# A change to a kernel

A Trainium2 kernel in raw Bass. Each change is traced through the code before it is run; then its result is given, and at the end why.

## The inputs

From the reference program:

~~~python
kernel_name = 'mk_gnn_resnorm_d2_gnn_r8_237d4e'
~~~

The reference program's inputs, by name, type and shape:

~~~text
x: float32 [6250, 128]
src: int32 [100000]
dst: int32 [100000]
edge_attr_3: float32 [100000, 3]
edge_weight: float32 [100000]
L0_gnn_W_lin: float32 [128, 128]
L0_gnn_Wf1: float32 [50, 128]
L0_gnn_bf1: float32 [128]
L0_gnn_Wf2: float32 [128, 128]
L0_gnn_bf2: float32 [128]
L0_gnn_Wm1: float32 [128, 128]
L0_gnn_bm1: float32 [128]
L0_gnn_Wm2: float32 [128, 128]
L0_gnn_bm2: float32 [128]
L1_gnn_W_up0: float32 [32, 32]
L1_gnn_W_up1: float32 [32, 32]
L1_gnn_mlp_w0: float32 [8, 64]
L1_gnn_mlp_b0: float32 [64]
L1_gnn_mlp_w1: float32 [64, 64]
L1_gnn_mlp_b1: float32 [64]
L1_gnn_mlp_w2: float32 [64, 128]
L1_gnn_mlp_b2: float32 [128]
L1_gnn_W_out0: float32 [64, 32]
L1_gnn_W_out1: float32 [64, 32]
~~~

## The kernel

This version passes the check below. Parts that the changes do not touch are left out, as marked.

~~~python
from contextlib import ExitStack
import math
import numpy as np
import concourse.bass as bass
from concourse import mybir
F32 = mybir.dt.float32
BF16 = mybir.dt.bfloat16
I32 = mybir.dt.int32
I16 = mybir.dt.int16
ALU = mybir.AluOpType
ACT = mybir.ActivationFunctionType
AXES = mybir.AxisListType
P = 128
HALF_CHUNKS = 4
HALF = HALF_CHUNKS * P
SLOTS = 4
PAIR = 2 * HALF
WINDOW = 128
UNIT_TILES = 4
WIDE = 4
LN_EPS = 1e-5
EXP_CAP = 40.0
RADIAL, CUTOFF = 50, 5.0
BESSEL = 8
MUL = 32
HIDDEN = 64
AVG_DEGREE = 16.0
SPREAD = 64
ROWS = RADIAL + BESSEL
FAR = 8.0
def padded_edges(edges):
    return -(-edges // (SLOTS * HALF)) * SLOTS * HALF
def pad_receiver(nodes):
    return -(-nodes // P) * P
class Counter:
    def __init__(self, eng=None, it=0):
        self.eng, self.it, self.known = eng, it, {}
    def value(self, scale, offset):
        if self.eng is None:
            return offset
        if (scale, offset) not in self.known:
            self.known[scale, offset] = self.eng.snap(self.it * scale + offset)
        return self.known[scale, offset]
class Half:
    def __init__(self, rel, count, counter=None):
        self.rel, self.count, self.counter = rel, count, counter or Counter()
        self.slot, self.pair_slot, self.parity = rel % SLOTS, rel // 2 % 2, rel % 2
    def real(self):
        return self.counter.eng is not None or 0 <= self.rel < self.count
    def before(self, k):
        return Half(self.rel - k, self.count, self.counter)
    def number(self, scale=1, plus=0):
        return self.counter.value(SLOTS * scale, self.rel * scale + plus)
    def upto(self, back=0):
        return self.counter.value(SLOTS, self.rel + 1 - back)
    def pair_upto(self, back=0):
        return self.counter.value(SLOTS // 2, self.rel // 2 + 1 - back)
    def pair(self):
        return self.counter.value(SLOTS // 2, self.rel // 2)
    def uses(self, scale, back=0):
        return self.counter.value(scale, (self.rel // SLOTS + 1 - back) * scale)
def wait(eng, sem, value):
    if not isinstance(value, int) or value > 0:
        eng.wait_ge(sem, value)
def all_halves(iterations, step, behind):
    count = iterations * SLOTS
    for n in range(count + behind):
        step(Half(n, count))
def for_halves(eng, iterations, step, behind, alone=()):
    count = iterations * SLOTS
    written = sorted(set(range(min(2, iterations))) | set(alone))
    for n, here in enumerate(written):
        for i in range(here * SLOTS, (here + 1) * SLOTS):
            step(Half(i, count))
        end = (written + [iterations])[n + 1]
        if end > here + 1:
            with eng.Fori(here + 1, end) as it:
                counter = Counter(eng, it)
                for s in range(SLOTS):
                    step(Half(s, count, counter))
    for n in range(count, count + behind):
        step(Half(n, count))
class Unit:
    def __init__(self, rel, tiles, rows, counter=None):
        self.rel, self.tiles, self.rows, self.counter = rel, tiles, rows, counter or Counter()
        self.slot, self.wide_slot = rel % 2, rel % WIDE
        self.cols = tiles * P if rows == P else rows
    def upto(self, back=0):
        return self.counter.value(WIDE, self.rel + 1 - back)
    def uses(self, scale):
        return self.counter.value(scale, (self.rel // WIDE + 1) * scale)
    def tile(self, scale=1, plus=0):
        return self.counter.value(WIDE * UNIT_TILES * scale, self.rel * UNIT_TILES * scale + plus)
def fixed_unit(number, nodes):
    if number < 0 or number * UNIT_TILES * P >= nodes:
        return None
    left = nodes - number * UNIT_TILES * P
    tiles = min(UNIT_TILES, -(-left // P))
    assert tiles == 1 or left >= tiles * P
    return Unit(number, tiles, min(P, left))
def for_units(eng, nodes, step, behind):
    whole = nodes // (UNIT_TILES * P) // WIDE
    units = -(-nodes // (UNIT_TILES * P))
    peeled = min(1, whole)
    for n in range(WIDE * peeled):
        step(lambda k: fixed_unit(n - k, nodes))
    if whole > peeled:
        with eng.Fori(peeled, whole) as it:
            counter = Counter(eng, it)
            for s in range(WIDE):
                step(lambda k: Unit(s - k, UNIT_TILES, P, counter))
    for n in range(WIDE * whole, units + behind):
        step(lambda k: fixed_unit(n - k, nodes))
def each_unit(eng, nodes, step):
    def own(back):
        if back(0) is not None:
            step(back(0))
    for_units(eng, nodes, own, 0)
def complete_after(edges, nodes, halves):
    whole = nodes // (UNIT_TILES * P)
    ends = [edges / HALF * math.sqrt((u + 1) * UNIT_TILES * P / nodes) for u in range(whole)]
    return [min(2 * math.ceil((e + 1.5) / 2), halves) for e in ends] + [halves]
def build(nc, x, src, dst, edge_attr, edge_weight, W_lin, Wf1, bf1, Wf2, bf2, Wm1, bm1, Wm2, bm2,
          W_up0, W_up1, mlp_w0, mlp_b0, mlp_w1, mlp_b1, mlp_w2, mlp_b2, W_out0, W_out1, out, ctx):
    nodes, chans = x.shape
    edges = src.shape[0]
    iterations = edges // (SLOTS * HALF)
    halves = iterations * SLOTS
    chunks = halves * HALF_CHUNKS
    pairs = halves // 2
    pair_chunks = PAIR // P
    tiles = -(-nodes // P)
    last_unit = -(-nodes // (UNIT_TILES * P)) - 1
    units = [fixed_unit(u, nodes) for u in range(last_unit + 1)]
    complete = complete_after(edges, nodes, halves)
    early = [u for u in units if complete[u.rel] < halves]
    late = units[len(early):]
    assert len(early) >= 2 and len(late) == 2
    width = tiles * P + P
    all_windows = width // WINDOW
    assert chans == P and pairs <= P and all_windows % 2 == 0
    def sb(name, shape, dt=F32):
        return ctx.enter_context(nc.sbuf_tensor(name, shape, dt))
    def sem(name):
        return ctx.enter_context(nc.semaphore(name))
    def sems(name, n):
        return [sem(f"{name}{i}") for i in range(n)]
    h_dram = nc.dram_tensor("h_table", (nodes, P), F32).ap()
    v_dram = nc.dram_tensor("up_table", (nodes, P), F32).ap()
    near_dram = nc.dram_tensor("near_lengths", (halves, HALF), F32).ap()
    emb_dram = nc.dram_tensor("radial_embedding", (pairs, 2 * BESSEL, HALF), F32).ap()
    x_sb = sb("x_sb", [P, tiles, P])
    sums = sb("sums", [P, 2, width])
    scratch = sums[:, 1, :]
    windows_iota = sb("windows_iota", [P, all_windows * WINDOW], I16)
    iota = sb("iota", [P, WINDOW])
    ident = sb("ident", [P, P])
    ones = sb("ones", [P, 1])
    ones_bf = sb("ones_bf", [3, P], BF16)
    eps = sb("eps", [P, 1])
    exp_scale = sb("exp_scale", [P, 1])
    exp_bias = sb("exp_bias", [P, 1])
    is_radial, is_bessel = sb("is_radial", [P, 1]), sb("is_bessel", [P, 1])
    half_const = sb("half_const", [P, 1])
    W_lin_sb, W_linT = sb("W_lin_sb", [P, P]), sb("W_linT", [P, P])
    Wf1_sb = sb("Wf1_sb", [SPREAD + RADIAL, P])
    Wf2_sb, Wm1_sb, Wm2_sb = (sb(n, [P, P]) for n in ("Wf2_sb", "Wm1_sb", "Wm2_sb"))
    W_up_sb, W_outA, W_outB = (sb(n, [P, P]) for n in ("W_up_sb", "W_outA", "W_outB"))
    W_out_in = sb("W_out_in", [P, 2, MUL])
    w0_sb = sb("w0_sb", [2 * BESSEL, P])
    w1_sb = sb("w1_sb", [P, P])
    w2_sb = sb("w2_sb", [P, P])
    cols = sb("cols", [P, 6])
    bf1_c, bf1_s, bm1_c, bm1_s, b0_c, b1_c = (cols[:, i:i + 1] for i in range(6))
    brow = sb("brow", [1, 3, P])
    brest = sb("brest", [1, 3, P])
    bparts = sb("bparts", [1, 3, 3 * P], BF16)
    bias3 = sb("bias3", [3, 3, P], BF16)
    neg_centers = sb("neg_centers", [P, 1])
    dst_f = sb("dst_f", [pairs, PAIR])
    fits_row = sb("fits_row", [pairs, 1])
    sorted_flag = sb("sorted_flag", [1, 1], I32)
    senders = sb("senders", [P, pairs, pair_chunks], I32)
    dstT = sb("dstT", [P, pairs, pair_chunks])
    relT = sb("relT", [P, pairs, pair_chunks])
    dirT = sb("dirT", [P, pairs, pair_chunks, 3])
    bases = sb("bases", [1, halves], I32)
    wt_space = sb("wt_space", [P, PAIR])
    wt_rows = wt_space[0:pairs, :]
    all_chunks = pairs * pair_chunks
    attr = scratch[0:pairs, 0:3 * PAIR]
    squares = scratch[:, 3 * PAIR:3 * PAIR + 3 * all_chunks]
    norm = wt_space[:, 0:all_chunks]
    assert 3 * PAIR + 3 * all_chunks <= width
    sent = sb("sent", [P, SLOTS, HALF_CHUNKS, P])
    basis = sb("basis", [P, 2, HALF])
    soft = sb("soft", [P, 2, HALF])
    hid = sb("hid", [P, 2, HALF])
    src_i = sb("src_i", [pairs, PAIR], I32)
    dst_i = sb("dst_i", [pairs, PAIR], I32)
    msg = sb("msg", [P, 2, HALF_CHUNKS, 2 * P + MUL])
    dots = sb("dots", [P, 2, HALF_CHUNKS, 3, MUL])
    dot = sb("dot", [P, 2, HALF_CHUNKS, MUL])
    onehot = sb("onehot", [P, 2, HALF_CHUNKS, WINDOW])
    emb_in = sb("emb_in", [2 * BESSEL, 2, HALF])
    h1 = sb("h1", [P, 2, HALF])
    h2 = sb("h2", [P, 2, HALF])
    msg_flat = msg[:, :, :, :].rearrange("p a b c -> p (a b c)")
    src_f, rel2 = msg_flat[0:pairs, 0:PAIR], msg_flat[0:pairs, PAIR:2 * PAIR]
    rel_f = rel2.rearrange("g (a b) -> g a b", b=HALF)
    def rows_of(like):
        return like[0:pairs, :, :].rearrange("p a b -> p (a b)")
    fits, beyond = rows_of(soft), rows_of(hid)
    unit_in = sb("unit_in", [P, WIDE, UNIT_TILES, P])
    unit_T = sb("unit_T", [P, 2, UNIT_TILES * P])
    unit_soft = [unit_in[:, q].rearrange("p t c -> p (t c)") for q in range(2)]
    unit_hid = [unit_in[:, 2 + q].rearrange("p t c -> p (t c)") for q in range(2)]
    rows_out = [h[:, q, :].rearrange("p (t c) -> p t c", c=P) for h in (h1, h2) for q in range(2)]
    stats = sb("stats", [P, 2, UNIT_TILES, 6])
    mean_var = sb("mean_var", [P, len(units), UNIT_TILES, 2])
    inverse = sb("inverse", [P, len(units), UNIT_TILES])
    inverse_all = sb("inverse_all", [P, len(units), UNIT_TILES])
    lowest = sb("lowest", [P, 1])
    bank = [ctx.enter_context(nc.psum_tensor(f"bank{i}", [P, HALF], F32)) for i in range(8)]
# ... lines 225 to 237 left out
    d_wlin, d_weights, d_bias = sem("d_wlin"), sem("d_weights"), sem("d_bias")
    d_x, d_bases, d_up = sems("d_x", len(units)), sem("d_bases"), sem("d_up")
    d_bparts = sem("d_bparts")
    s_blocks = sem("s_blocks")
# ... lines 242 to 252 left out
    def unit_sems(phase):
        by_dma = {"stored": sems(f"{phase}_stored", WIDE)}
        return by_dma | {k: sem(f"{phase}_{k}") for k in
                         ("turned", "copied", "product", "ready")}
    def dense_sems(phase):
        return {k: sem(f"{phase}_{k}") for k in
                ("first", "capped", "soft_e", "soft_l", "hidden", "second", "stats", "moments",
                 "log", "inverse", "saved", "normed", "turned", "copied", "product")}
    def norm_sems(phase):
        return {k: sem(f"{phase}_{k}") for k in
                ("second", "stats", "moments", "log", "inverse", "saved")}
    table0 = unit_sems("tab0")
    dense0, dense0_any = dense_sems("den0"), dense_sems("any0")
    dense1, dense1_any = norm_sems("den1"), norm_sems("any1")
    s_rows, s_done = sem("s_rows"), sem("s_done")
    def edge_sems(layer):
        by_dma = {"r_in": sems(f"L{layer}_r_in", 2), "landed": sems(f"L{layer}_landed", SLOTS)}
        own = (("squared", "basis", "capped", "exped", "logged", "soft"),
               ("act1", "filt2", "act2", "dots", "scaled", "dot", "ways"))[layer]
        return by_dma | {k: sem(f"L{layer}_{k}") for k in
                         ("filt1", "filt", "msg", "window", "added") + own}
    L0, L1 = edge_sems(0), edge_sems(1)
    every = [{k: sems(f"every{n}_{k}", 2) for k in ("onehot", "window", "added")} for n in range(2)]
    def stores_of(slot):
        return 16 * (last_unit // WIDE + (slot <= last_unit % WIDE))
    def ways_at(h):
        return h.rel - 8 if h.counter.eng is None and 8 <= h.rel < 8 + 14 else None
    def early_at(n):
        return next((u for u in early if complete[u.rel] == n), None)
    def row_tile(u, t):
        return x_sb[0:u.rows, u.rel * UNIT_TILES + t, :]
    def unit_cols(u):
        return slice(u.rel * UNIT_TILES * P, u.rel * UNIT_TILES * P + u.cols)
    def table_rows(u):
        first = u.rel * UNIT_TILES * P
        return sums[0:u.rows, 1, first:first + u.tiles * P].rearrange("p (t c) -> p t c", c=P)
    dir_columns = dirT[:, :, :, :].rearrange("p g j c -> p (g j c)")
    block = ctx.enter_context(nc.Block())
    def at(start, size):
        return slice(start, start + size) if isinstance(start, int) else bass.ds(start, size)
    def by_chunk(tile_T, h):
        columns = tile_T[:, :, :].rearrange("p a b -> p (a b)")
        return columns[:, at(h.number(HALF_CHUNKS), HALF_CHUNKS)]
    @block.gpsimd
    def _(pool):
# ... lines 298 to 303 left out
        def constant(ins):
            made[0] += 1
            ins.then_inc(s_const, 1)
            pool.wait_ge(s_const, made[0])
# ... lines 308 to 335 left out
        def table_stored(sm):
            for s in range(WIDE):
                pool.wait_ge(sm["stored"][s], stores_of(s))
        def gather(sm, table):
            for n in range(halves):
                if n >= SLOTS:
                    pool.wait_ge(sm["msg"], n - SLOTS + 1)
# ... lines 343 to 351 left out
        gather(L0, h_dram)
        pool.wait_ge(s_table, 16 * len(units))
        gather(L1, v_dram)
    @block.sync
    def _(sp):
        sp.dma_start(W_lin_sb[:], W_lin).then_inc(d_wlin, 16)
        def load_features(u):
            rows = x[unit_cols(u), :]
            sp.dma_start(x_sb[0:u.rows, u.rel * UNIT_TILES:u.rel * UNIT_TILES + u.tiles, :],
                         rows.rearrange("(t p) c -> p t c", p=u.rows)).then_inc(d_x[u.rel], 16)
            if u.rel == 1:
                sp.dma_start(src_i[:], src.rearrange("(g e) -> g e", e=PAIR))\
                    .then_inc(d_rows[0], 16)
        def store_table(sm, table, u):
            wait(sp, sm["ready"], u.upto())
            rows = table[unit_cols(u), :]
            sp.dma_start(rows.rearrange("(t p) c -> p t c", p=u.rows),
                         rows_out[u.wide_slot][0:u.rows, 0:u.tiles, :])\
                .then_inc(sm["stored"][u.wide_slot], 16)
        for u in units:
            load_features(u)
        for u in units:
            store_table(table0, h_dram, u)
            if u.rel == len(units) - 3:
                sp.wait_ge(s_near, 1)
                sp.dma_start(near_dram.rearrange("(g a) e -> g (a e)", a=2), wt_rows)\
# ... lines 378 to 429 left out
        def load_embedding(h):
            if h.parity:
                return
            g = h.pair_slot
            wait(sp, L1["filt1"], h.pair_upto(2))
            sp.dma_start(emb_in[:, g, :],
                         emb_dram[at(h.pair(), 1), :, :].rearrange("a k e -> (a k) e"))\
                .then_inc(L1["r_in"][g], 16)
        def store_units(some, ready, table, rows_of_unit, sem):
            for u in some:
                sp.wait_ge(ready, u.rel + 1)
                rows = table[unit_cols(u), :]
                sp.dma_start(rows.rearrange("(t p) c -> p t c", p=u.rows), rows_of_unit(u))\
                    .then_inc(sem, 16)
        def out_rows(u):
            return x_sb[0:u.rows, u.rel * UNIT_TILES:u.rel * UNIT_TILES + u.tiles, :]
        for s in range(2):
            sp.wait_ge(d_emb[s], 32 * iterations)
        for n in range(SLOTS):
            load_embedding(Half(n, halves))
        store_units(units, s_rows, v_dram, table_rows, s_table)
        for n in range(SLOTS, halves):
            load_embedding(Half(n, halves))
        store_units(units, s_done, out, out_rows, s_out)
        sp.wait_ge(s_out, 16 * len(units))
    @block.scalar
    def _(act):
# ... lines 457 to 462 left out
        def copy_turned(sm, u):
            wait(act, sm["turned"], u.upto())
            wait(act, sm["product"], u.upto(2))
            a.activation(unit_T[:, u.slot, 0:u.cols], bank[u.slot][:, 0:u.cols], ACT.Copy)\
                .then_inc(sm["copied"], 1)
        def copy_product(sm, u):
            wait(act, sm["product"], u.upto())
            wait(act, sm["stored"][u.wide_slot], u.rel // WIDE * 16)
            a.activation(rows_out[u.wide_slot][0:u.rows, 0:u.tiles, :],
                         quads[2 + u.slot][0:u.rows, 0:u.tiles, :], ACT.Copy)\
                .then_inc(sm["ready"], 1)
        for n in range(len(units) + 2):
            if n < len(units):
                copy_turned(table0, units[n])
            if n >= 2:
                copy_product(table0, units[n - 2])
        a.preload_act_table_set("natural_log_exp_and_others")
        def number_windows():
            for q in range(2):
                a.activation(numbers[q], iota[:, :], ACT.Copy).then_inc(s_numbers, 1)
        act.wait_ge(s_const, 8)
        number_windows()
        def unit_soft_log(sm, u):
            wait(act, sm["capped"], u.upto())
            tile_ = unit_soft[u.slot][:, 0:u.cols]
            a.activation(tile_, tile_, ACT.Exp).then_inc(sm["soft_e"], 1)
            wait(act, sm["soft_e"], u.upto())
            a.activation(tile_, tile_, ACT.Ln, scale=0.5, bias=half_const[:, :])\
                .then_inc(sm["soft_l"], 1)
        def root(sm, u):
            rows, q = slice(0, u.rows), slice(0, u.tiles)
            wait(act, sm["moments"], u.upto())
            a.activation(inverse[rows, u.rel, q], mean_var[rows, u.rel, q, 1], ACT.Ln,
                         bias=eps[rows, :]).then_inc(sm["log"], 1)
            wait(act, sm["log"], u.upto())
            a.activation(inverse[rows, u.rel, q], inverse[rows, u.rel, q], ACT.Exp, scale=-0.5)\
                .then_inc(sm["inverse"], 1)
        def all_roots(sm):
            act.wait_ge(sm["moments"], len(units))
            a.activation(inverse_all[:, :, :], mean_var[:, :, :, 1], ACT.Ln, bias=eps[:, :])\
                .then_inc(sm["log"], 1)
            act.wait_ge(sm["log"], 1)
            a.activation(inverse_all[:, :, :], inverse_all[:, :, :], ACT.Exp, scale=-0.5)\
                .then_inc(sm["inverse"], 1)
        def make_basis(h):
            g = h.pair_slot
            used = slice(0, SPREAD + ROWS)
            rows = basis[used, g, :]
            wait(act, L0["r_in"][g], h.uses(64))
            a.activation(rows, rows, ACT.Square, bias=neg_centers[used, :])\
                .then_inc(L0["squared"], 1)
            wait(act, L0["squared"], h.pair_upto())
            a.activation(rows, rows, ACT.Exp, scale=exp_scale[used, :], bias=exp_bias[used, :])\
                .then_inc(L0["basis"], 1)
        def soft_log(sm, parity, n, cols_n, use):
            wait(act, sm["capped"], use)
            tile_ = soft[:, parity, 0:cols_n]
            a.activation(tile_, tile_, ACT.Exp).then_inc(sm[n[0]], 1)
            wait(act, sm[n[0]], use)
            a.activation(tile_, tile_, ACT.Ln, scale=0.5, bias=half_const[:, :])\
                .then_inc(sm[n[1]], 1)
        def layer0(h):
            if h.parity == 0 and h.real():
                make_basis(h)
            b = h.before(2)
            if b.real():
                soft_log(L0, b.parity, ("exped", "logged"), HALF, b.upto())
            if h.rel == 0:
                act.dma_start(attr, edge_attr.rearrange("(g e) c -> g (e c)", e=PAIR))\
                    .then_inc(d_rows[3], 16)
            if ways_at(h) == 7:
                act.wait_ge(s_ways_copied, 6)
                a.activation(squares, dir_columns, ACT.Square).then_inc(s_norm, 1)
            if ways_at(h) == 9:
                act.wait_ge(s_norm, 2)
                a.activation(norm, norm, ACT.Sqrt).then_inc(s_norm, 1)
                a.preload_act_table_set("natural_log_exp_and_others")
            u = early_at(h.rel - 9)
            if u is not None:
                unit_soft_log(dense0, u)
            u = early_at(h.rel - 11)
            if u is not None:
                root(dense0, u)
        act.wait_ge(s_weights, 1)
        all_halves(iterations, layer0, 4)
        for u in late:
            unit_soft_log(dense0, u)
        for u in late:
            root(dense0, u)
        for u in units:
            unit_soft_log(dense0_any, u)
        all_roots(dense0_any)
        a.preload_act_table_set("silu_and_others")
        def layer1(h):
            if h.parity == 0 and h.real():
                g = h.pair_slot
                wait(act, L1["filt1"], h.pair_upto())
                wait(act, L1["filt2"], h.pair_upto(2))
                a.activation(h1[:, g, :], bank[0][:], ACT.Silu, bias=b0_c).then_inc(L1["act1"], 1)
            if h.parity == 1:
                b = h.before(1)
                if b.real():
                    g = b.pair_slot
                    wait(act, L1["filt2"], b.pair_upto())
                    wait(act, L1["filt"], b.upto(3))
                    a.activation(h2[:, g, :], bank[1][:], ACT.Silu, bias=b1_c)\
                        .then_inc(L1["act2"], 1)
            u = early_at(h.rel - 8)
            if u is not None:
                wait(act, dense1["moments"], u.upto())
                a.preload_act_table_set("natural_log_exp_and_others")
                root(dense1, u)
                a.preload_act_table_set("silu_and_others")
        all_halves(iterations, layer1, 1)
        a.preload_act_table_set("natural_log_exp_and_others")
        for u in late:
            root(dense1, u)
        all_roots(dense1_any)
    @block.tensor
    def _(pe):
        t_ = nc.tensor
        pe.wait_ge(s_ident, 1)
        pe.wait_ge(d_wlin, 16)
        t_.transpose(bank[6][:, 0:P], W_lin_sb[:], ident[:]).then_inc(s_wT, 1)
        turns = [0]
        def turn_rows(rows):
            if turns[0] >= 2:
                pe.wait_ge(s_turned, turns[0] - 1)
            for j, r in enumerate(rows):
                last = t_.transpose(quads[6 + turns[0] % 2][:, j, 0:pairs], r,
                                    ident[0:pairs, 0:pairs])
            last.then_inc(s_turn, 1)
            turns[0] += 1
        def turn_all(tile_rows):
            for j in range(0, pair_chunks, 4):
                turn_rows([tile_rows[:, (j + i) * P:(j + i + 1) * P] for i in range(4)])
        pe.wait_ge(s_wTc, 1)
        def turn_unit(sm, u):
            pe.wait_ge(d_x[u.rel], 16)
            wait(pe, sm["copied"], u.upto(2))
            for t in range(u.tiles):
                last = t_.transpose(bank[u.slot][:, t * P:t * P + u.rows], row_tile(u, t),
                                    ident[0:u.rows, 0:u.rows])
            last.then_inc(sm["turned"], 1)
        def product_unit(sm, u, weight):
            wait(pe, sm["copied"], u.upto())
            wait(pe, sm["ready"], u.upto(2))
            for t in range(u.tiles):
                last = t_.matmul(quads[2 + u.slot][0:u.rows, t, :],
                                 unit_T[:, u.slot, t * P:t * P + u.rows], weight[:],
                                 start=True, stop=True)
            last.then_inc(sm["product"], 1)
        for u in units:
            turn_unit(table0, u)
            if u.rel >= 1:
                product_unit(table0, units[u.rel - 1], W_linT)
            if u.rel == 6:
                pe.wait_ge(s_dve, 1)
                turn_all(src_f)
        product_unit(table0, units[-1], W_linT)
        pe.wait_ge(s_dve, 3)
        turn_all(rel2)
        pe.wait_ge(s_fits, 1)
        pe.wait_ge(s_const, 1)
        pe.wait_ge(s_turned, 4)
        t_.matmul(bank[6][0:1, 0:1], fits_row[:], ones[0:pairs, :], start=True, stop=True)\
            .then_inc(s_flag, 1)
        def turn_ways(part):
            c, first = part // 2, part % 2 * 4
            if part == 0:
                pe.wait_ge(d_rows[3], 16)
            wait(pe, s_ways_copied, part)
            for j in range(first, first + 4):
                last = t_.transpose(quads[3][:, j - first, 0:pairs],
                                    attr[:, j * P * 3 + c:((j + 1) * P - 1) * 3 + c + 1:3],
                                    ident[0:pairs, 0:pairs])
            last.then_inc(s_ways_turned, 1)
        def products(out_bank, n_tiles, rows, lhs, weight, which):
            for j in range(n_tiles):
                t_.matmul(out_bank[0:rows, j, :], lhs(j), weight, start=(j == 0), stop=False,
                          skip_group_check=True)
            return t_.matmul(out_bank[0:rows, 0:n_tiles, :], ones_bf[:, 0:rows],
                             bias3[:, which:which + 1, :].broadcast_to([3, n_tiles, P]),
                             start=False, stop=True, skip_group_check=True)
# ... lines 647 to 674 left out
        def after(h, k):
            return Half(h.rel + k, h.count, h.counter)
# ... lines 677 to 690 left out
        def filter0(h):
            p = h.parity
            b = h.before(1)
            wait(pe, L0["msg"], b.upto())
            wait(pe, L0["soft"], h.upto())
            products(filtB[0], HALF_CHUNKS, P, lambda j: hid[:, p, j * P:(j + 1) * P],
                     Wf2_sb[:], 0).then_inc(L0["filt"], 1)
        def hidden1(h):
            g = h.pair_slot
            wait(pe, L1["r_in"][g], h.uses(16))
            b = h.before(2)
            wait(pe, L1["act1"], b.pair_upto())
            t_.matmul(bank[0][:, :], w0_sb[:], emb_in[:, g, :], start=True, stop=True)\
                .then_inc(L1["filt1"], 1)
        def second1(h):
            g = h.pair_slot
            wait(pe, L1["act1"], h.pair_upto())
            b = h.before(2)
            wait(pe, L1["act2"], b.pair_upto())
            t_.matmul(bank[1][:, :], w1_sb[:], h1[:, g, :], start=True, stop=True)\
                .then_inc(L1["filt2"], 1)
        def filter1(h):
            p, g = h.parity, h.pair_slot
            b = h.before(2)
            wait(pe, L1["msg"], b.upto())
            wait(pe, L1["act2"], h.pair_upto())
            rows = slice(p * HIDDEN, (p + 1) * HIDDEN)
            products(filtB[p], HALF_CHUNKS, P, lambda j: h2[rows, g, j * P:(j + 1) * P],
                     w2_sb[rows, :], 2).then_inc(L1["filt"], 1)
        def first_unit(sm, u, out_bank):
            wait(pe, L0["added"], complete[u.rel] if sm is dense0 else halves)
            t_.matmul(out_bank[:, 0:u.cols], Wm1_sb[:], sums[:, 0, unit_cols(u)],
                      start=True, stop=True).then_inc(sm["first"], 1)
        def add_features(out_quads, u):
            return t_.matmul(out_quads[0:u.rows, 0:u.tiles, :], ident[0:u.rows, 0:u.rows],
                             x_sb[0:u.rows, u.rel * UNIT_TILES:u.rel * UNIT_TILES + u.tiles, :],
                             start=False, stop=True, skip_group_check=True)
        def second_unit(sm, u, out_quads):
            wait(pe, sm["hidden"], u.upto())
            products(out_quads, u.tiles, u.rows,
                     lambda t: unit_hid[u.slot][:, t * P:t * P + u.rows], Wm2_sb[:], 1)
            add_features(out_quads, u).then_inc(sm["second"], 1)
        def turn_new(sm, u, out_bank):
            wait(pe, sm["normed"], u.upto())
            for t in range(u.tiles):
                last = t_.transpose(out_bank[:, t * P:t * P + u.rows], row_tile(u, t),
                                    ident[0:u.rows, 0:u.rows])
            last.then_inc(sm["turned"], 1)
        def up_unit(sm, u, out_quads):
            wait(pe, sm["copied"], u.upto())
            pe.wait_ge(d_up, 16 * 18)
            for t in range(u.tiles):
                last = t_.matmul(out_quads[0:u.rows, t, :],
                                 unit_T[:, u.slot, t * P:t * P + u.rows], W_up_sb[:],
                                 start=True, stop=True)
            last.then_inc(sm["product"], 1)
        def layer0(h):
            if ways_at(h) is not None and ways_at(h) < 6:
                turn_ways(ways_at(h))
            if h.parity == 0 and h.real():
# ... lines 751 to 757 left out
            u = early_at(h.rel - 7)
            if u is not None:
                wait(pe, s_rows, u.upto(1))
                first_unit(dense0, u, bank[3])
            u = early_at(h.rel - 9)
            if u is not None:
                second_unit(dense0, u, quads[3])
            u = early_at(h.rel - 11)
            if u is not None and u is not early[-1]:
                turn_new(dense0, u, bank[3])
            u = early_at(h.rel - 12)
            if u is not None and u is not early[-1]:
                up_unit(dense0, u, quads[3])
        def finish0():
            a, b, c = early[-1], late[0], late[1]
            first_unit(dense0, b, bank[0])
            first_unit(dense0, c, bank[1])
            turn_new(dense0, a, bank[3])
            second_unit(dense0, b, quads[6])
            second_unit(dense0, c, quads[7])
            up_unit(dense0, a, quads[3])
            turn_new(dense0, b, bank[0])
            turn_new(dense0, c, bank[1])
            up_unit(dense0, b, quads[6])
            up_unit(dense0, c, quads[7])
        def units_any():
            for u in units:
                first_unit(dense0_any, u, bank[0])
                second_unit(dense0_any, u, quads[6])
                wait(pe, dense0_any["saved"], u.upto())
            for u in units:
                turn_new(dense0_any, u, bank[0])
                up_unit(dense0_any, u, quads[6])
                wait(pe, s_rows, u.upto())
        def output_unit(sm, u, out_quads):
            wait(pe, L1["added"], complete[u.rel] if sm is dense1 else halves)
            pe.wait_ge(s_weights, 2)
            for t in range(u.tiles):
                first = (u.rel * UNIT_TILES + t) * P
                for k, w in enumerate((W_outA, W_outB)):
                    t_.matmul(out_quads[0:u.rows, t, :], sums[:, k, first:first + u.rows], w[:],
                              start=(t == k == 0), stop=False, skip_group_check=True)
            add_features(out_quads, u).then_inc(sm["second"], 1)
        def outputs_any():
            for u in units:
                output_unit(dense1_any, u, quads[6])
                wait(pe, dense1_any["saved"], u.upto())
        def layer1(h):
# ... lines 806 to 816 left out
            u = early_at(h.rel - 6)
            if u is not None:
                wait(pe, s_done, u.upto(2))
                output_unit(dense1, u, quads[6 + u.slot])
        def layer0_any(h):
            if ways_at(h) == 0:
                for part in range(6):
                    turn_ways(part)
            if h.parity == 0:
                hidden0(h)
            filter0(h)
            every_window(L0, every[0], h, 1)
        def layer1_any(h):
            if h.parity == 0:
                hidden1(h)
                second1(h)
            filter1(h)
            every_window(L1, every[1], h, 2)
        def tables_read(sm):
            pe.wait_ge(sm["ready"], last_unit + 1)
# ... lines 837 to 850 left out
        with pe.If(flag):
            all_halves(iterations, layer1, 5)
            wait(pe, s_done, len(early))
            for u in late:
                output_unit(dense1, u, quads[6 + u.slot])
        with pe.Else():
# ... lines 857 to 859 left out
    def _(dve):
        v = nc.vector
        steps = [0]
        def then(ins):
            steps[0] += 1
            ins.then_inc(s_own, 1)
            dve.wait_ge(s_own, steps[0])
        turned = [0]
        def copy_turn(tile_T):
            for j in (0, 4):
                turned[0] += 1
                dve.wait_ge(s_turn, turned[0])
                v.tensor_copy(tile_T[:, :, j:j + 4].rearrange("p g j -> p j g"),
                              quads[6 + (turned[0] - 1) % 2][:, :, 0:pairs]).then_inc(s_turned, 1)
# ... lines 874 to 902 left out
        then(v.tensor_scalar(lowest[:], pair_no[:], float(complete[0] // 2),
                             float(UNIT_TILES * P), ALU.is_ge, ALU.mult))
        for u in early[1:]:
            then(v.tensor_scalar(is_bessel[:], pair_no[:], float(complete[u.rel] // 2),
                                 float(UNIT_TILES * P), ALU.is_ge, ALU.mult))
# ... lines 908 to 939 left out
        def one_hots(h, sm):
            p = h.parity
            b = h.before(2)
            wait(dve, sm["window"], b.upto())
            v.tensor_tensor(onehot[:, p],
                            by_chunk(relT, h).rearrange("p (j a) -> p j a", a=1)
                            .broadcast_to([P, HALF_CHUNKS, WINDOW]),
                            numbers[p].rearrange("p (a n) -> p a n", a=1)
                            .broadcast_to([P, HALF_CHUNKS, WINDOW]), ALU.is_equal)
        def add_window(sm, h, outputs, base):
            ps = winps[h.parity][:, :].rearrange("p (k n) -> p k n", n=WINDOW)
            wait(dve, sm["window"], h.upto())
            b = h.before(1)
            wait(dve, sm["added"], b.upto())
            here = sums[:, 0:outputs, at(base, WINDOW)]
            v.tensor_tensor(here, here, ps[:, 0:outputs, :], ALU.add).then_inc(sm["added"], 1)
        def cap0(h):
            p = h.parity
            b = h.before(2)
            wait(dve, L0["soft"], b.upto())
            wait(dve, L0["filt1"], h.upto())
            v.tensor_scalar(soft[:, p, :], filtA[h.slot][:, :], bf1_c, EXP_CAP, ALU.add, ALU.min)\
                .then_inc(L0["capped"], 1)
        def soft0(h):
            p = h.parity
            b = h.before(2)
            wait(dve, L0["filt"], b.upto())
            wait(dve, L0["logged"], h.upto())
            v.scalar_tensor_tensor(out=hid[:, p, :], in0=filtA[h.slot][:, :], scalar=bf1_s,
                                   in1=soft[:, p, :], op0=ALU.add, op1=ALU.max)\
                .then_inc(L0["soft"], 1)
        def msg0(h):
            p = h.parity
            wait(dve, L0["filt"], h.upto())
            wait(dve, L0["landed"][h.slot], h.uses(64))
            b = h.before(2)
            wait(dve, L0["window"], b.upto())
            v.tensor_tensor(msg[:, p, :, 0:P], filtB[0], sent[:, h.slot], ALU.mult)\
                .then_inc(L0["msg"], 1)
# ... lines 979 to 1012 left out
            def load_bases(first, n):
                if n <= 0:
                    return []
                _, values = nc.values_load_multi_w_load_instructions(
                    bases[0:1, at(first, n)], engines=[mybir.EngineType.DVE], min_val=0,
                    max_val=width - WINDOW, skip_runtime_bounds_check_because="receivers are nodes")
                return values
# ... lines 1020 to 1024 left out
        def copy_way(part):
            c, first = part // 2, part % 2 * 4
            dve.wait_ge(s_ways_turned, part + 1)
            v.tensor_copy(dirT[:, :, first:first + 4, c].rearrange("p g j -> p j g"),
                          quads[3][:, :, 0:pairs]).then_inc(s_ways_copied, 1)
        def lengths():
            dve.wait_ge(s_norm, 1)
            dve.wait_ge(d_near, 16)
            v.tensor_reduce(norm, squares.rearrange("p (e c) -> p e c", c=3), AXES.X, ALU.add)\
                .then_inc(s_norm, 1)
        def unit_directions():
            dve.wait_ge(s_norm, 3)
            then(v.tensor_scalar(norm, norm, 1e-12, None, ALU.add))
            some = all_chunks // 2
            for first in (0, some):
                then(v.reciprocal(bank[3][:, 0:some], norm[:, first:first + some]))
                three = dir_columns[:, 3 * first:3 * (first + some)]\
                    .rearrange("p (e c) -> p e c", c=3)
                then(v.tensor_tensor(three, three,
                                     bank[3][:, 0:some].rearrange("p (e a) -> p e a", a=1)
                                     .broadcast_to([P, some, 3]), ALU.mult))
        def output_weights():
            dve.wait_ge(d_up, 16 * 18)
            out_scale = 1.0 / (math.sqrt(2 * MUL) * AVG_DEGREE)
            root3 = math.sqrt(3.0)
            for k, w_sb in enumerate((W_outA, W_outB)):
                v.tensor_scalar(w_sb[0:MUL, 0:MUL], W_out_in[0:MUL, k, :], out_scale, None,
                                ALU.mult)
                for c in range(3):
                    cs = slice(MUL * (c + 1), MUL * (c + 2))
                    last = v.tensor_scalar(w_sb[cs, MUL + c:P:3], W_out_in[cs, k, :],
                                           out_scale * (root3 if k else 1.0), None, ALU.mult)
            last.then_inc(s_weights, 1)
        def cap_unit(sm, u, source):
            wait(dve, sm["first"], u.upto())
            v.tensor_scalar(unit_soft[u.slot][:, 0:u.cols], source[:, 0:u.cols], bm1_c, EXP_CAP,
                            ALU.add, ALU.min).then_inc(sm["capped"], 1)
        def max_unit(sm, u, source):
            wait(dve, sm["soft_l"], u.upto())
            wait(dve, sm["second"], u.upto(2))
            v.scalar_tensor_tensor(out=unit_hid[u.slot][:, 0:u.cols], in0=source[:, 0:u.cols],
                                   scalar=bm1_s, in1=unit_soft[u.slot][:, 0:u.cols], op0=ALU.add,
                                   op1=ALU.max).then_inc(sm["hidden"], 1)
        def statistics(sm, u, source):
            rows = slice(0, u.rows)
            wait(dve, sm["second"], u.upto())
            for t in range(u.tiles):
                last = v.bn_stats(stats[rows, u.slot, t, :], source[rows, t, :])
            last.then_inc(sm["stats"], 1)
            wait(dve, sm["stats"], u.upto())
            for t in range(u.tiles):
                last = v.bn_aggr(mean_var[rows, u.rel, t, :], stats[rows, u.slot, t, :])
            last.then_inc(sm["moments"], 1)
        def normalise(u, source, scales, signal):
            rows = slice(0, u.rows)
            for t in range(u.tiles):
                last = v.tensor_scalar(row_tile(u, t), source(t), mean_var[rows, u.rel, t, 0:1],
                                       scales[rows, u.rel, t:t + 1], ALU.subtract, ALU.mult)
            last.then_inc(signal, 1)
        def normed_unit(u, source):
            wait(dve, dense0["inverse"], u.upto())
            normalise(u, lambda t: source[0:u.rows, t, :], inverse, dense0["normed"])
        def copy_turned(sm, u, source):
            wait(dve, sm["turned"], u.upto())
            wait(dve, sm["product"], u.upto(2))
            v.tensor_copy(unit_T[:, u.slot, 0:u.cols], source[:, 0:u.cols]).then_inc(sm["copied"], 1)
        def copy_rows(sm, u, source):
            wait(dve, sm["product"], u.upto())
            v.tensor_scalar(table_rows(u), source[0:u.rows, 0:u.tiles, :], 1.0 / math.sqrt(MUL),
                            None, ALU.mult).then_inc(s_rows, 1)
        def clear_sums(u):
            end = width if u is units[-1] else u.rel * UNIT_TILES * P + u.cols
            v.memset(sums[:, 0, u.rel * UNIT_TILES * P:end], 0.0)
        def save_unit(sm, u, source):
            v.tensor_copy(x_sb[0:u.rows, u.rel * UNIT_TILES:u.rel * UNIT_TILES + u.tiles, :],
                          source[0:u.rows, 0:u.tiles, :]).then_inc(sm["saved"], 1)
        def finish0():
            a, b, c = early[-1], late[0], late[1]
            cap_unit(dense0, b, bank[0])
            cap_unit(dense0, c, bank[1])
            normed_unit(a, quads[3])
            max_unit(dense0, b, bank[0])
            max_unit(dense0, c, bank[1])
            for u in units:
                dve.sem_inc(dense0_any["capped"], 1)
            copy_turned(dense0, a, bank[3])
            statistics(dense0, b, quads[6])
            statistics(dense0, c, quads[7])
            copy_rows(dense0, a, quads[3])
            normed_unit(b, quads[6])
            normed_unit(c, quads[7])
            copy_turned(dense0, b, bank[0])
            copy_turned(dense0, c, bank[1])
            copy_rows(dense0, b, quads[6])
            copy_rows(dense0, c, quads[7])
            for u in units:
                dve.sem_inc(dense0_any["moments"], 1)
            for u in late:
                clear_sums(u)
        def units_any():
            output_weights()
            dve.wait_ge(dense0["soft_l"], len(units))
            dve.wait_ge(dense0["inverse"], len(units))
            for u in units:
                cap_unit(dense0_any, u, bank[0])
                max_unit(dense0_any, u, bank[0])
                statistics(dense0_any, u, quads[6])
                save_unit(dense0_any, u, quads[6])
            dve.wait_ge(dense0_any["inverse"], 1)
            for u in units:
                dve.wait_ge(dense0_any["saved"], len(units))
                normalise(u, lambda t: row_tile(u, t), inverse_all, dense0_any["normed"])
                copy_turned(dense0_any, u, bank[0])
                copy_rows(dense0_any, u, quads[6])
                clear_sums(u)
        def done_unit(u, source):
            wait(dve, dense1["inverse"], u.upto())
            normalise(u, lambda t: source[0:u.rows, t, :], inverse, s_done)
        def outputs_any():
            dve.wait_ge(dense1["inverse"], len(units))
            for u in units:
                statistics(dense1_any, u, quads[6])
                save_unit(dense1_any, u, quads[6])
            dve.wait_ge(dense1_any["inverse"], 1)
            dve.wait_ge(dense1_any["saved"], len(units))
            for u in units:
                normalise(u, lambda t: row_tile(u, t), inverse_all, s_done)
        def layer0(h, base):
            if ways_at(h) is not None and 1 <= ways_at(h) < 7:
                copy_way(ways_at(h) - 1)
            if ways_at(h) == 9:
                lengths()
            if ways_at(h) == 12:
                unit_directions()
            if h.rel == 24:
                output_weights()
            b1, b2, b4, b6 = (h.before(i) for i in (1, 2, 4, 6))
            if b1.real():
                cap0(b1)
            if b4.real():
                one_hots(b4, L0)
                msg0(b4)
            if b6.real():
                add_window(L0, b6, 1, base)
            if b2.real():
                soft0(b2)
            u = early_at(h.rel - 8)
            if u is not None:
                cap_unit(dense0, u, bank[3])
            u = early_at(h.rel - 9)
            if u is not None:
                max_unit(dense0, u, bank[3])
                clear_sums(u)
            u = early_at(h.rel - 10)
            if u is not None:
                statistics(dense0, u, quads[3])
            u = early_at(h.rel - 11)
            if u is not None and u is not early[-1]:
                normed_unit(u, quads[3])
            u = early_at(h.rel - 12)
            if u is not None and u is not early[-1]:
                copy_turned(dense0, u, bank[3])
            u = early_at(h.rel - 13)
            if u is not None and u is not early[-1]:
                copy_rows(dense0, u, quads[3])
        def layer1(h, base):
            b4, b6 = h.before(4), h.before(6)
            if b6.real():
                add_window(L1, b6, 2, base)
            if b4.real():
                one_hots(b4, L1)
                msg1(b4)
            u = early_at(h.rel - 7)
            if u is not None:
                statistics(dense1, u, quads[6 + u.slot])
            u = early_at(h.rel - 9)
            if u is not None:
                done_unit(u, quads[6 + u.slot])
        def finish1():
            for u in late:
                statistics(dense1, u, quads[6 + u.slot])
            for u in late:
                done_unit(u, quads[6 + u.slot])
            for u in units:
                dve.sem_inc(dense1_any["moments"], 1)
        def every_window(sm, ev, h, outputs):
            first = h.number(all_windows // 2)
            targets = by_chunk(dstT, h)
            def hots(i, q):
                lo = i * (2 * WINDOW) + (q - 2) * WINDOW
                v.tensor_tensor(onehot[:, q],
                                targets.rearrange("p (j a) -> p j a", a=1)
                                .broadcast_to([P, HALF_CHUNKS, WINDOW]),
                                windows_iota[:, bass.ds(lo, WINDOW)]
                                .rearrange("p (a n) -> p a n", a=1)
                                .broadcast_to([P, HALF_CHUNKS, WINDOW]), ALU.is_equal)\
                    .then_inc(ev["onehot"][q], 1)
            with dve.Fori(1, all_windows // 2 + 1) as i:
                use = dve.snap(i + first)
                more = dve.snap(use + 1)
                for q in range(2):
                    dve.wait_ge(ev["window"][q], use)
                    hots(i, q)
                for q in range(2):
                    ps = winps[q][:, :].rearrange("p (k n) -> p k n", n=WINDOW)
                    here = sums[:, 0:outputs, bass.ds(i * (2 * WINDOW) + (q - 2) * WINDOW, WINDOW)]
                    dve.wait_ge(ev["window"][q], more)
                    v.tensor_tensor(here, here, ps[:, 0:outputs, :], ALU.add)\
                        .then_inc(ev["added"][q], 1)
            dve.sem_inc(sm["window"], 1)
            dve.wait_ge(ev["added"][1], h.number(all_windows // 2, all_windows // 2 + 1))
            dve.sem_inc(sm["added"], 1)
        def layer0_any(h):
            if ways_at(h) == 0:
                for part in range(6):
                    copy_way(part)
            if ways_at(h) == 9:
                lengths()
            if ways_at(h) == 13:
                unit_directions()
            cap0(h)
            soft0(h)
            msg0(h)
            every_window(L0, every[0], h, 1)
        def layer1_any(h):
            msg1(h)
            every_window(L1, every[1], h, 2)
        dve.wait_ge(d_bases, 16)
        dve.wait_ge(s_flag, 2)
        flag = dve.value_load(sorted_flag[0:1, 0:1], min_val=0, max_val=1)
        dve.wait_ge(s_numbers, 2)
        dve.wait_ge(s_cleared, -(-width // HALF))
        own_steps = steps[0]
        with dve.If(flag):
            loop_layer(layer0, 6)
            finish0()
        with dve.Else():
            steps[0] = own_steps
            copy_turn(dstT)
            for k in range(all_windows):
                last = v.tensor_scalar(windows_iota[:, k * WINDOW:(k + 1) * WINDOW], iota[:],
                                       float(k * WINDOW), None, ALU.add)
            then(last)
            for u in units:
                dve.sem_inc(dense0["capped"], 1)
                dve.sem_inc(dense0["moments"], 1)
            for q in range(2):
                dve.sem_inc(every[0]["window"][q], 1)
                dve.sem_inc(every[0]["added"][q], 1)
            for_halves(dve, iterations, layer0_any, 0, range(2, 6))
            units_any()
        dve.wait_ge(s_table, 16 * len(units))
        v.memset(sums[:, 1, :], 0.0)
        dve.wait_ge(dense0_any["inverse"], 1)
        flag = dve.value_load(sorted_flag[0:1, 0:1], min_val=0, max_val=1)
        with dve.If(flag):
            loop_layer(layer1, 6)
            finish1()
        with dve.Else():
            for u in units:
                dve.sem_inc(dense1["moments"], 1)
            for q in range(2):
                dve.sem_inc(every[1]["window"][q], 1)
                dve.sem_inc(every[1]["added"][q], 1)
            for_halves(dve, iterations, layer1_any, 0)
            outputs_any()
def kernel(**inputs):
    import concourse.bacc as bacc
    from concourse.bass_utils import run_bass_kernel_spmd
    x = np.ascontiguousarray(inputs["x"])
    nodes = x.shape[0]
    edges = inputs["src"].shape[0]
    more = padded_edges(edges) - edges
    arrays = {"x": x}
    for name, fill in (("src", 0), ("dst", pad_receiver(nodes)), ("edge_attr_3", 0),
                       ("edge_weight", 0)):
        a = np.asarray(inputs[name])
        tail = np.full((more,) + a.shape[1:], fill, a.dtype)
        arrays[name] = np.ascontiguousarray(np.concatenate([a, tail]))
    for name in ("L0_gnn_W_lin", "L0_gnn_Wf1", "L0_gnn_bf1", "L0_gnn_Wf2", "L0_gnn_bf2",
                 "L0_gnn_Wm1", "L0_gnn_bm1", "L0_gnn_Wm2", "L0_gnn_bm2", "L1_gnn_W_up0",
                 "L1_gnn_W_up1", "L1_gnn_mlp_w0", "L1_gnn_mlp_b0", "L1_gnn_mlp_w1",
                 "L1_gnn_mlp_b1", "L1_gnn_mlp_w2", "L1_gnn_mlp_b2", "L1_gnn_W_out0",
                 "L1_gnn_W_out1"):
        arrays[name] = np.ascontiguousarray(inputs[name])
    nc = bacc.Bacc("TRN2", target_bir_lowering=False, num_devices=1)
    args = [nc.dram_tensor(f"in_{k}", a.shape, mybir.dt.from_np(a.dtype), kind="ExternalInput").ap()
            for k, a in arrays.items()]
    args.append(nc.dram_tensor("out", x.shape, F32, kind="ExternalOutput").ap())
    with ExitStack() as ctx:
        build(nc, *args, ctx)
    r = run_bass_kernel_spmd(nc, [{f"in_{k}": a for k, a in arrays.items()}], core_ids=[0])
    return r.results[0]["out"]
~~~

## The check

Each version is built for the chip and then run in the instruction-level simulator with its race detector on. The run must end, and the outputs must be finite and agree with the reference within bounds. A version can fail by a data race, a semaphore race, a deadlock, NaN or inf, wrong values, a read of memory that it has not written, or a refusal by the build. The simulator fills memory that was never written with NaN and refuses most reads of bytes that still belong to an earlier tile. The race detector takes semaphore waits and drains, with what follows from them, as order. Queue order serves between TensorE's matmuls and transposes, except in the row-tile case below; on another engine it does not order a compute instruction's write after an earlier compute instruction's read, whatever the distance. It also counts as data races, when nothing orders them, two engines on one PSUM bank and 32-partition quadrant, reads included; two matmuls from different row tiles of one tiling mode into one bank and quadrant; and two Pool instructions in which different Q7 cores both read or both write the same 16 partitions, the cores being counted from each operand's start partition. A wait on an engine's compute instruction covers its earlier compute instructions. Most reads of SBUF or PSUM bytes last written under another tensor's name are refused, padding included.

## Change 1, to the kernel above

~~~diff
--- before.py
+++ after.py
@@ -136,6 +136,8 @@
     early = [u for u in units if complete[u.rel] < halves]
     late = units[len(early):]
     assert len(early) >= 2 and len(late) == 2
+    served = units[:4], units[4:7], units[7:]
+    assert 7 < len(early)
     width = tiles * P + P
     all_windows = width // WINDOW
     assert chans == P and pairs <= P and all_windows % 2 == 0
@@ -545,11 +547,15 @@
                 root(dense0, u)
         act.wait_ge(s_weights, 1)
         all_halves(iterations, layer0, 4)
+        for u in served[0]:
+            unit_soft_log(dense0_any, u)
         for u in late:
             unit_soft_log(dense0, u)
+        for u in served[1]:
+            unit_soft_log(dense0_any, u)
         for u in late:
             root(dense0, u)
-        for u in units:
+        for u in served[2]:
             unit_soft_log(dense0_any, u)
         all_roots(dense0_any)
         a.preload_act_table_set("silu_and_others")
@@ -1100,12 +1106,13 @@
                           source[0:u.rows, 0:u.tiles, :]).then_inc(sm["saved"], 1)
         def finish0():
             a, b, c = early[-1], late[0], late[1]
+            dve.wait_ge(dense0_any["soft_l"], len(served[0]))
             cap_unit(dense0, b, bank[0])
             cap_unit(dense0, c, bank[1])
             normed_unit(a, quads[3])
             max_unit(dense0, b, bank[0])
             max_unit(dense0, c, bank[1])
-            for u in units:
+            for u in served[1] + served[2]:
                 dve.sem_inc(dense0_any["capped"], 1)
             copy_turned(dense0, a, bank[3])
             statistics(dense0, b, quads[6])
@@ -1123,11 +1130,19 @@
                 clear_sums(u)
         def units_any():
             output_weights()
-            dve.wait_ge(dense0["soft_l"], len(units))
-            dve.wait_ge(dense0["inverse"], len(units))
+            dve.wait_ge(dense0["soft_l"], len(early))
+            dve.wait_ge(dense0["inverse"], len(early))
             for u in units:
                 cap_unit(dense0_any, u, bank[0])
                 max_unit(dense0_any, u, bank[0])
+                if u is served[0][-1]:
+                    for _ in late:
+                        dve.sem_inc(dense0["capped"], 1)
+                    dve.wait_ge(dense0["soft_l"], len(units))
+                if u is served[1][-1]:
+                    for _ in late:
+                        dve.sem_inc(dense0["moments"], 1)
+                    dve.wait_ge(dense0["inverse"], len(units))
                 statistics(dense0_any, u, quads[6])
                 save_unit(dense0_any, u, quads[6])
             dve.wait_ge(dense0_any["inverse"], 1)
@@ -1173,8 +1188,12 @@
                 cap_unit(dense0, u, bank[3])
             u = early_at(h.rel - 9)
             if u is not None:
+                assert h.rel < halves + 3
                 max_unit(dense0, u, bank[3])
                 clear_sums(u)
+            if h.rel == halves + 3:
+                for u in served[0]:
+                    dve.sem_inc(dense0_any["capped"], 1)
             u = early_at(h.rel - 10)
             if u is not None:
                 statistics(dense0, u, quads[3])
@@ -1265,7 +1284,7 @@
                 last = v.tensor_scalar(windows_iota[:, k * WINDOW:(k + 1) * WINDOW], iota[:],
                                        float(k * WINDOW), None, ALU.add)
             then(last)
-            for u in units:
+            for u in early:
                 dve.sem_inc(dense0["capped"], 1)
                 dve.sem_inc(dense0["moments"], 1)
             for q in range(2):
~~~

### Trace

1. The diff, hunk by hunk.
 - `served` splits the units into 0..3, 4..6 and 7 on, with `assert 7 < len(early)`.
 - ScalarE: the `dense0_any` soft logs, which write `unit_soft` in place, are placed before, between and after the two `late` passes.
 - VectorE `finish0`: a wait on `dense0_any["soft_l"]` ≥ 4 is added, and the later `capped` increments now cover only `served[1] + served[2]`.
 - `units_any`: the first waits drop to `len(early)`. Two increments of `dense0["capped"]` come after unit 3, and two of `dense0["moments"]` after unit 6.
 - VectorE `layer0`: an assert is added, and four increments of `dense0_any["capped"]` at `halves + 3`.
 - Else branch: the initial increments cover `early` only.

2. Do the asserts hold? `len(late) == 2` is asserted by the passing version, so `7 < len(early)` needs ten units. The space condition `3 * PAIR + 3 * all_chunks <= width` is 3072 + 24·pairs ≤ width. At about 16 edges per node that gives more than about 4700 nodes, so ten units or more. This is plausible. For `h.rel < halves + 3`: ScalarE runs `all_halves(iterations, layer0, 4)`, so its last rel is `halves + 3`. Its `root` for early[-1] comes at complete + 11, so complete ≤ halves − 8 if every early root is to run, and `finish0` needs that root for `normed_unit(a)`. Then `max_unit` is at most at halves + 1, and the assert holds.

3. Counts in the sorted branch. `dense0_any["capped"]` gets 4 at `halves + 3` and the rest in `finish0`, which totals `len(units)`. ScalarE waits for 1..4, then 5..7, then 8 on. `dense0["capped"]` gets one per early unit, then b and c. VectorE waits for `soft_l` ≥ 4 before `cap_unit(b)`. ScalarE reaches served[0] after its layer0 loop, whose last root needs the moments of early[-1], and `statistics` for that unit is at most at halves + 2. No cycle arises. The tail of `loop_layer` is left out, but its argument 6 fits rels up to halves + 5.

4. Counts in the unsorted branch. `dense0["capped"]` and `["moments"]` start at `len(early)`, which serves ScalarE's early logs and roots. `units_any` waits for `len(early)` and serves units 0..3. It then raises `capped` by 2 and waits for `soft_l` at `len(units)`; ScalarE's next work is the late logs, so it advances. Units 4..6 follow, then two `moments`, and the late roots supply `inverse`. Units 7 on match served[2]. The order agrees on both engines, so there is no deadlock.

5. Is the first block of ScalarE writes ordered in the sorted branch? Units 0..3 overwrite `unit_soft` slots 0, 1, 0, 1. The last earlier reader is `max_unit` of early[-1], with early[-2] in the other slot. ScalarE has already met `wait(act, sm["moments"], u.upto())` in the root of early[-1]. Those moments are attached to a `bn_aggr` after that `max_unit`, and a wait on an engine's compute instruction covers its earlier compute instructions. So the four increments at `halves + 3` need not carry this order. The following `cap_unit(b)` is covered by `dve.wait_ge(dense0_any["soft_l"], len(served[0]))`, which is attached to the Ln. This place is clean.

6. Is the second block ordered? VectorE `finish0` runs:
 `max_unit(dense0, b, bank[0])`, `max_unit(dense0, c, bank[1])`, then `dve.sem_inc(dense0_any["capped"], 1)` for served[1] and served[2].
 Each `max_unit` reads `in1=unit_soft[u.slot]`, and b and c have consecutive rels, so both slots are read. ScalarE after the late logs runs units 4, 5, 6 with `wait(act, sm["capped"], u.upto())`, then `a.activation(tile_, tile_, ACT.Exp)` into slots 0, 1, 0. Values 5..7 come from the `sem_inc` alone. The increment that marks the `max_unit` result is `dense0["hidden"]`, and only PE waits for it.

7. Does the `sem_inc` stand for completion of the reads? The Trainium skill's PSUM page states that an increment on a sequencer instruction, as opposed to one attached to the engine instruction, can fire while the earlier engine instruction is still in flight. VectorE has no wait between `max_unit(c)` and the increments. The waits inside `max_unit(c)` are `soft_l`, set by ScalarE's late log, and `second` ≥ c.rel − 1, which is the unit early[-1]; neither depends on `max_unit(b)` or (c). The old code put every `dense0_any` log after the late roots, whose `moments` wait did depend on them through `hidden` and `second`. Now served[1] comes ahead of those roots. So ScalarE's Exp into the slot can overlap VectorE's read of 512 columns on all partitions. The printed `every_window` acts accordingly: it does `dve.wait_ge(ev["added"][1], ...)` before `dve.sem_inc(sm["added"], 1)`.

8. The same question in `units_any`. After `max_unit` of unit 3, which reads `unit_soft[1]`, comes `dve.sem_inc(dense0["capped"], 1)` twice, with `statistics` only later. ScalarE's late log then writes both slots by Exp. Slot 0 (unit 2) is closed by the `second` wait in unit 2's `statistics`. Slot 1 is not: `max_unit` of unit 3 has no completion wait before the increments. The pattern thus stands in both branches. After unit 6 the increments are of `moments`; the late roots read `mean_var` of late units, and VectorE waits for `inverse` before it writes those entries, so that place closes.

9. Values. In the sorted branch the overwritten `unit_soft` contents are dummy inputs, at most about 40, so Exp stays finite. `unit_hid` would be wrong only if the overlap happened in time; the detector needs no such overlap.

10. Weighing. Counts agree and nothing hangs. The fault met first is ScalarE's in-place Exp of served[1] (or the late log in the other branch) against VectorE's `max_unit` read of `unit_soft`, ordered only by a bare sequencer increment. The remaining doubt is whether the detector lets that increment cover earlier VectorE instructions. The forecast is a data race.

Verdict before the run: it fails with a data race (chance of passing: 27 in 100).

### Result

The version failed with a data race.

~~~text
RaceCondition: Single-core race (core 0)
WRITE(unit_in) without proper synchronization with prior op READ(unit_in) which is DVE instruction #1249, but this WRITE is only synchronized with DVE instructions through #1243.
Prior Instruction I-22716 : DVE TensorScalarPtr wait:S[den0_second]>=11 out=[dt.float32@unit_in_set+1024:[[2048, 128], [1, 106]]] in=[dt.float32@bank1_set:[[512, 128], [1, 106]], dt.float32@cols_set+3:[[6, 128], [1, 1]], dt.float32@unit_in_set:[[2048, 128], [1, 106]]] op0=AluOpType.add reverse0=False op1=AluOpType.max reverse1=False apply_transpose=False is_tensor_scalar_addr=False is_scalar_tensor_tensor=True is_tensor_tensor_scan=False negate_second_output=False  update:S[den0_hidden]++1
Current Instruction I-7771 : ACT Activation wait:S[any0_capped]>=5 out=[dt.float32@unit_in_set:[[2048, 128], [1, 512]]] in=[dt.float32@unit_in_set:[[2048, 128], [1, 512]], 0, 1, 0] func=ActivationFunctionType.Exp  update:S[any0_soft_e]++1
~~~

## Trying a fix

Steps 6 and 7 found it: DVE #1249 is `max_unit(dense0, c, bank[1])`, and `any0_capped` ≥ 5 comes from bare increments, so ScalarE is synchronised only through #1243. VectorE must wait for `hidden` before incrementing; step 8's place needs the same.

~~~diff
--- before.py
+++ after.py
@@ -1113,4 +1113,5 @@
             max_unit(dense0, b, bank[0])
             max_unit(dense0, c, bank[1])
+            dve.wait_ge(dense0["hidden"], len(units))
             for u in served[1] + served[2]:
                 dve.sem_inc(dense0_any["capped"], 1)
@@ -1137,4 +1138,5 @@
                 max_unit(dense0_any, u, bank[0])
                 if u is served[0][-1]:
+                    dve.wait_ge(dense0_any["hidden"], len(served[0]))
                     for _ in late:
                         dve.sem_inc(dense0["capped"], 1)
~~~

`hidden` reaches `len(units)` at `max_unit(c)` and 4 at unit 3's `max_unit`, so neither wait can hang. Each closes the reads before the increments, and through `soft_l` also orders ScalarE's last Ln before its next Exp in the same slot. The first block and the `moments` increments are covered by other waits. The remaining risk is a later fault near the moved logs or in left-out lines; a pass is likely. Chance of passing: 88 in 100.

The patched version passed the check.

The run confirms the wait in `finish0`; the patched version was not run on a chip. The patch cures the fault and keeps the three-way split. VectorE now waits for its last `max_unit` to complete before it raises `capped` and starts `copy_turned(dense0, a, bank[3])`. The hunk in `units_any` mends step 8's place, but no run tested it alone, and no printed message shows the Else branch being taken.

## Why change 1 failed

The rule is in the Trainium skill's PSUM page: a sequencer-only increment may fire while earlier engine work is in flight. The same bare increments stand in the passing kernel. There every `dense0_any` log followed `root` of the late units, whose `moments` wait depends on `statistics`, on `second`, and so on `hidden` of b and c. On a chip the overlap could overwrite real input of unit c (not run).

The trace in hindsight. The forecast was right, by the real cause; steps 6 and 7 decided it. Step 7, "read of 512 columns": this fits unit b's read in slot 1, but the reported read, unit c in slot 0, covers 106. Step 9, "dummy inputs": when unit 4 runs, slot 0 holds unit c's soft log, a real operand of `max_unit`. Settled: 13 units, 11 of them early, so the assert of step 2 holds, and the detector does not let a bare increment cover earlier VectorE work that VectorE has neither waited for nor drained. Step 8's second fault, unit 3's `max_unit` read of slot 1 against the late log of rel 11, is closed in the patched version by the wait on `dense0_any["hidden"]`; this rests on the code, since the reported run took the sorted branch. Steps 2 and 3 leaned on a degree guess and the left-out `loop_layer`.

To carry over. When work on one engine is moved earlier past a wait, check whether that wait was what ordered it after another engine's reads; a bare VectorE `sem_inc` after the read does not replace an increment attached to the reading instruction, unless VectorE has first waited for the completion of that instruction or of a later compute instruction, or has executed an explicit drain after the read.
